# A change to a kernel

A Trainium2 kernel in raw Bass. Each change is traced through the code before it is run; then its result is given, and at the end why.

## The inputs

From the reference program:

~~~python
kernel_name = 'mk_gnn_resnorm_d2_gnn_r32_a4d7d7'
~~~

The reference program's inputs, by name, type and shape:

~~~text
x: float32 [3125, 256]
src: int32 [53125]
dst: int32 [53125]
edge_attr_3: float32 [53125, 3]
L0_gnn_W1: float32 [256, 256]
L0_gnn_a_src1: float32 [4, 64]
L0_gnn_a_dst1: float32 [4, 64]
L0_gnn_b1: float32 [256]
L0_gnn_W2: float32 [256, 256]
L0_gnn_a_src2: float32 [1, 256]
L0_gnn_a_dst2: float32 [1, 256]
L0_gnn_b2: float32 [256]
L1_gnn_W: float32 [256, 256]
L1_gnn_a_src: float32 [8, 32]
L1_gnn_a_dst: float32 [8, 32]
L1_gnn_edge_W: float32 [256, 3]
L1_gnn_edge_b: float32 [256]
L1_gnn_bias: float32 [256]
~~~

## The kernel

This version passes the check below. Parts that the changes do not touch are left out, as marked.

~~~python
from contextlib import ExitStack
import concourse.bass as bass
from concourse import mybir
F32 = mybir.dt.float32
I32 = mybir.dt.int32
BF16 = mybir.dt.bfloat16
ALU = mybir.AluOpType
ACT = mybir.ActivationFunctionType
AX = mybir.AxisListType
P = 128
N = 3125
D = 256
E = 53125
BLOCKS = -(-N // P)
FULL = N // P
REST = N - FULL * P
TILES = -(-E // P)
SLOTS = TILES + BLOCKS - 1
B = 11
K = SLOTS // B
BPAD = 12
Q = SLOTS // 4
BIG = 1.0e30
FAR = 200000.0
RING = 3
EPS = 1e-5
SLOPE = 0.2
SEED = 4
GATHERS = ((0, 4), (4, 8), (8, B))
FACES = ((0, 2), (2, 4), (4, 6), (6, 8), (8, 10), (10, B))
G = len(FACES)
assert SLOTS == B * K and SLOTS == 4 * Q and Q <= P
HEADS = (4, 1, 8)
CH = tuple(D // h for h in HEADS)
COLS = (CH[0] + 2, CH[1] + 2, CH[2] + 1)
VALS = tuple(h * c for h, c in zip(HEADS, COLS))
ROW = tuple(v + h for v, h in zip(VALS, HEADS))
VMAX, RMAX = max(VALS), max(ROW)
SELF = (True, True, False)
META = tuple(h + 3 for h in HEADS)
EARLY = (1, 1, 4)
HOTS = ((0, 6), (6, B))
OWNER = ("AVAAVAAVAAV", "VAAAAAAAAAA", "VVVAPAPAPAP")
OWN = tuple({e: tuple(s for s in range(B) if o[s] == e) for e in "VAP"} for o in OWNER)
LEAD = (3, 2, 2)
TROW = 8
XPART = 4
PAIRS = (BLOCKS + 1) // 2
READY = (range(0, 8), range(8, 14), range(14, 20), range(20, BLOCKS))
NR = len(READY)
BIASED = 11
LATE = B // 2
FIRST = 3
AHEAD = 11
PEN_F, PEN_B, PEN_L, PEN_R, START = range(5)
AT = (
    dict(tops2=1, links=3, finish=5, mask=6, scores=7, tops=10, hot=4, load=5,
         link=5, exp=7, weights=8, hotT=(3, 4), copy=8,
         endsT=2, cols=4, weightsT=7, hotP=(1, 2), adst=6, scoresT=9),
    dict(tops2=0, links=1, finish=5, mask=6, scores=7, tops=10, hot=3, load=8,
         link=2, exp=7, weights=7, hotT=(0, 1), copy=7,
         endsT=1, cols=4, weightsT=7, hotP=(0, 1), adst=5, scoresT=8),
    dict(links=2, finish=5, mask=10, scores=5, tops=10, hot=7, load=7,
         link=3, exp=6, weights=8, hotT=(2, 6), copy=9,
         endsT=1, cols=4, weightsT=7, hotP=(1, 5), adst=3, scoresT=8),
)
def faces(k):
    if k == 0:
        late = ((6, 0), (7, 1), (8, 2), (9, 3), (10, 4), (10, 5))
        return [(i, 2, i) for i in range(G)] + [(p, 3, i) for p, i in late]
    return [(p, k + 3, i) for i, p in enumerate((0, 2, 4, 6, 8, 9))] if k + 3 < K else []
class Batch:
    def __init__(self, j, u):
        self.j, self.u = (j + u // RING), u % RING
        self.k = self.j * RING + self.u
    def after(self, n):
        return Batch(self.j, self.u + n)
def gat_kernel(nc, x, src, dst, edge_attr, w1, as1, ad1, b1, w2, as2, ad2, b2, w3, as3, ad3, edge_w, edge_b, b3, out):
    ctx = ExitStack()
    with ctx:
        def sb(name, shape, dt=F32):
            return ctx.enter_context(nc.sbuf_tensor(name, shape, dt))
        def dram(name, shape, dt=F32):
            return nc.dram_tensor(name, shape, dt, kind="Internal").ap()
        def sem(name):
            return ctx.enter_context(nc.semaphore(name))
# ... lines 87 to 114 left out
        seg = sb("seg", [8 * B, P])
        expT = sb("expT", [8 * B, 2, P])
        runs = sb("runs", [1, 2, 8 * (B + 1)])
        linkrow = sb("linkrow", [1, 2, 8 * B])
        rise = sb("rise", [1, 8])
        drop = sb("drop", [1, 8])
        scale = sb("scale", [2, 8])
        wgt = sb("wgt", [P, RING, 8 * B])
        prod = sb("prod", [P, 2, 2 * D])
        dots = sb("dots", [P, RING, 8, B])
        wts = [sb(f"wts{l}", [P, 2, D + 2 * HEADS[l]]) for l in range(3)]
        bias = sb("bias", [P, 3, D])
        edgew3 = sb("edgew3", [30, D], BF16)
        ident = sb("ident", [P, P])
        identb = sb("identb", [P, P], BF16)
        pidx = sb("pidx", [P, 1])
# ... lines 131 to 135 left out
        def tile(*shape):
            n = 1
            for d in shape:
                n *= d
            at[0] += n
            t = flat[:, at[0] - n:at[0]]
            if len(shape) == 1:
                return t
            return t.rearrange("p (u c) -> p u c", u=shape[0]) if len(shape) == 2 else t.rearrange(
                "p (u c n) -> p u c n", u=shape[0], c=shape[1])
        qz = qzr[:, :].rearrange("p (i b h) -> p i b h", i=3, b=BLOCKS)
# ... lines 147 to 161 left out
        def part(at, n, p=Q):
            return late[0:p, at:at + n]
        flg = part(0, 4 * 5 * P).rearrange("p (c t e) -> p c t e", c=4, t=5)
        attr_g = part(2560, 1536).rearrange("p (c e j) -> p c e j", c=4, j=3)
# ... lines 166 to 179 left out
        dead = sums[:, 2 * TILES:3 * TILES]
        slot_gt = sums[0:BLOCKS - 1, 1248:1248 + K * BPAD]
        slot_gt2 = sums[0:BLOCKS - 1, 1728:1728 + SLOTS]
        siota = sums[0:BLOCKS - 1, 2168:2168 + K * BPAD]
        siota2 = sums[0:BLOCKS - 1, 2648:2648 + SLOTS]
        counts = sums[:, 3088:3088 + 2 * (BLOCKS - 1)].rearrange("p (i b) -> p i b", i=2)
        bounds = sums[:, 3224:3224 + BLOCKS - 1]
        bound = sums[0:BLOCKS - 1, 3250:3251]
        within = sums[0:BLOCKS - 1, 3251:3252]
        misc = sums[:, 3140:3220]
        lastx, firstx = sums[0:Q, 3188:3193], sums[0:Q, 3196:3201]
        beside = sums[0:Q, 3204:3212].rearrange("p (t c) -> p t c", t=2)
        wide_id = sums[:, 6212:6212 + 3 * P]
        tail_i = sums[0:1, 3300:3300 + 2 * P].bitcast(I32)
        tail_f = sums[0:1, 3600:3600 + 3 * P]
        car1 = sums[0:Q, 5700:6212].rearrange("p (c e) -> p c e", c=4)
        w3in = sums[:, 4000:4000 + 2 * D].rearrange("p (c n) -> p c n", c=2)
        wprod = sums[:, 4600:4600 + 2 * D].rearrange("p (c n) -> p c n", c=2)
        bank = [ctx.enter_context(nc.psum_tensor(f"bank{i}", [P, 512], F32)) for i in range(8)]
        ps_hot, ps_T, ps_e = bank[0], bank[1], bank[2]
        ps_hotb = [[bank[i][:, :].bitcast(BF16) for i in two] for two in ((0, 7), (0, 7), (0, 0))]
        AD, WT, QT, FAC = 0, 264, 352, 440
        ps_left, ps_right = ps_T[0:1, 256:256 + 8 * (B + 1)], ps_T[0:1, 352:352 + 8 * B]
        ps_col = ps_T[0:8 * B, 440:442]
        ps_sum = ([bank[i] for i in (3, 4, 5, 6)], [bank[i] for i in (3, 4, 5, 6)], [bank[i] for i in (3, 4)])
        ps_enc = bank[5]
        ps_hdst = [bank[i] for i in (6, 7)]
        ps_yT = [[bank[i] for i in two] for two in ((3, 4), (0, 7), (0, 7))]
        ps_y = [[bank[i] for i in two] for two in ((5, 6), (1, 2), (1, 2))]
        names = (
            "hot hotp hotT "
            "ad sc1 sc2 sc3 sc "
            "scT scp top0 topf top "
            "endp runl runr "
            "link col seg1 seg "
            "rdrop rrise rscale fac resc "
            "diff exp mask wp w fresh "
            "mulv mula mulp agg add "
            "facep encp enc prod dot "
            "yTp yT yp tval tad biased "
            "h1 h2 h3 "
            "selfq selfz selfr selfm selfx selfa e5 e6 e7 ex e8 "
            "self2 sum stat aggr std rst shf scl norm norm2").split()
        ev = {n: sem("ev_" + n) for n in names}
        s_passed = {}
        s_x = [sem(f"s_x{i}") for i in range(FULL // XPART)]
        s_pad = sem("s_pad")
        s_w = sem("s_w")
        s_late = sem("s_late")
        s_apad = sem("s_apad")
        s_avec = [sem(f"s_avec{l}") for l in range(3)]
# ... lines 231 to 244 left out
        def need(eng, name, count):
            if isinstance(count, int) and count <= 0:
                return
            eng.wait_ge(ev[name], count + SEED)
        def need_apart(eng, *waits):
            for w, c in waits:
                if isinstance(w, str):
                    need(eng, w, c)
                else:
                    eng.wait_ge(w, c)
                if not isinstance(c, int):
                    eng.sem_inc(s_passed[eng], 1)
        def seeded(eng, which):
            for n in which.split():
                eng.sem_inc(ev[n], SEED)
        def done(inst, name):
            return inst.then_inc(ev[name], 1)
        def in_step(*steps, of=range(-BLOCKS, 2 * BLOCKS)):
            for i in of:
                for body, ahead in steps:
                    if 0 <= i + ahead < BLOCKS:
                        body(i + ahead)
        twos = [range(j, min(j + 2, BLOCKS)) for j in range(0, BLOCKS, 2)]
        def table_written(eng, l):
            for u in range(TROW):
                eng.wait_ge(s_tab[l][u], 16 * len(range(u, BLOCKS, TROW)))
        def weighted(eng, l, k, s):
            e = OWNER[l][s]
            before = sum(K * len(OWN[i][e]) for i in range(l))
            need(eng, {"V": "mulv", "A": "mula", "P": "mulp"}[e],
                 before + k * len(OWN[l][e]) + OWN[l][e].index(s) + 1)
        def own(l, b):
            if l == 1:
                return selfs[1][:, b, 0:D].unsqueeze(1)
            return selfs[0][:, b, :].rearrange("p (h c) -> p h c", h=HEADS[0])[:, :, 0:CH[0]]
        def blocks_done(l, blocks):
            return l * K * B + TILES + blocks[-1]
        def ready_after(t, s):
            return [g for g, r in enumerate(READY) if r[-1] + 1 < BLOCKS and t.k * B + s + 1 == TILES + r[-1]]
        def sum_bank(l, t, s):
            return ps_sum[l][(t.k * B + s) % len(ps_sum[l])]
        def links_left(t, H):
            return chain[0:1, t.u, 0:H * (B + 1)]
        def links_right(t, H):
            return chain[0:1, t.u, 8 * (B + 1):8 * (B + 1) + H * B]
        def batches(eng, body):
            for k in range(K):
                body(Batch(k // RING, k % RING), K - k)
        def block_regs(eng, tag):
            return [[eng.alloc_register(f"{tag}{u}_{i}") for i in range(B)] for u in range(RING)]
        MARKS = {}
        block = ctx.enter_context(nc.Block())
        @block.vector
        def _(dve):
            s_passed[dve] = sem("s_passed_dve")
            v = nc.vector
            seeded(dve, "hot sc1 sc2 sc3 sc top0 topf top runl runr fresh rdrop seg1 seg diff mask "
                        "resc mulv add prod dot tad biased h3 selfq selfz selfr e5 e6 e7 e8 sum stat aggr rst shf norm")
            regs = block_regs(dve, "blk_dve")
            step = [0]
            def ch(inst):
                step[0] += 1
                inst.then_inc(p_dve, 1)
                dve.wait_ge(p_dve, step[0])
                return step[0]
            def mark(name):
                MARKS[name] = step[0]
            def ones_cols(l):
                H, V, C = HEADS[l], COLS[l], CH[l]
                for u in range(TROW):
                    ch(v.memset(trow[:, u, 0:H * V].rearrange("p (h c) -> p h c", h=H)[:, :, C:V], 1.0))
            ones_cols(0)
            mark("ONES_DONE")
            def products(l):
                H = HEADS[l]
                dve.wait_ge(s_avec[l], 32)
                for i in range(2):
                    ch(v.tensor_tensor(wprod, wts[l][:, :, 0:D],
                                       avec[l][:, i, :].unsqueeze(1).to_broadcast([P, 2, D]), ALU.mult))
                    ch(v.tensor_reduce(wts[l][:, :, D + i * H:D + (i + 1) * H],
                                       wprod.rearrange("p c (h n) -> p c h n", h=H), AX.X, ALU.add))
# ... lines 326 to 414 left out
            def edge_parts():
                dve.wait_ge(s_got[2], 16 * 4)
                parts = [attr_p[:, i, :, :, :].rearrange("p c j e -> p (c j) e") for i in range(3)]
                left = attr_r.rearrange("p (n e) -> p n e", e=P)
                ch(v.tensor_copy(left.rearrange("p (c j) e -> p c j e", c=4), attr_g.rearrange("p c e j -> p c j e")))
                ch(v.tensor_copy(parts[0], left))
                ch(v.tensor_tensor(left, left, parts[0], ALU.subtract))
                ch(v.tensor_copy(parts[1], left))
                ch(v.tensor_tensor(parts[2], left, parts[1], ALU.subtract))
            def edge_weights():
                dve.wait_ge(s_late, 16 * 5)
                ch(v.tensor_copy(edgew_p[:, 0, :], edgew[:, :]))
                ch(v.tensor_tensor(edgewr[:, :], edgew[:, :], edgew_p[:, 0, :], ALU.subtract))
                ch(v.tensor_copy(edgew_p[:, 1, :], edgewr[:, :]))
                ch(v.tensor_tensor(edgew_p[:, 2, :], edgewr[:, :], edgew_p[:, 1, :], ALU.subtract))
                mark("PARTS_DONE")
            def statistics(blocks, first):
                for b in blocks:
                    need(dve, "sum", first + b + 1)
                    done(v.bn_stats(stats[:, b % 2, :], nodes[:, b, :]), "stat")
                for b in blocks:
                    need(dve, "stat", first + b + 1)
                    done(v.bn_aggr(meanvar[:, b, :], stats[:, b % 2, :]), "aggr")
            def inverse(blocks, first):
                i = (first // BLOCKS) * PAIRS + blocks[0] // 2 + 1
                need(dve, "std", i)
                r = rstd[:, blocks[0]:blocks[-1] + 1]
                done(v.reciprocal(r, r), "rst")
                need(dve, "rst", i)
                return r
# ... lines 445 to 457 left out
            def last_weights(g):
                lo, hi = READY[g][0], READY[g][-1] + 1
                n = 2 * NR + g + 1
                need(dve, "add", blocks_done(2, READY[g]))
                z = sums[:, 0:BLOCKS * VALS[2]].rearrange("p (b h c) -> p b h c", b=BLOCKS, h=8)[:, lo:hi, :, CH[2]]
                done(v.tensor_scalar(zr[:, lo:hi, :], z, 1e-10, None, ALU.max), "selfz")
                need(dve, "selfz", n)
                done(v.reciprocal(zr[:, lo:hi, :], zr[:, lo:hi, :]), "selfr")
            def closing(two):
                r = inverse(two, BLOCKS)
                done(v.scalar_tensor_tensor(shift[:, two[0]:two[-1] + 1], meanvar[:, two[0]:two[-1] + 1, 0],
                                            -1.0, r, ALU.mult, ALU.mult), "shf")
            def heads(t):
                return t.rearrange("p (h c) -> p h c", h=HEADS[0])
            def front(b):
                need(dve, "selfa", b + 1)
                t = own(0, b)
                done(v.tensor_tensor(t, t, qz[:, 2, b, 0:HEADS[0]].unsqueeze(2).to_broadcast([P, HEADS[0], CH[0]]),
                                     ALU.mult), "e5")
            def front2(b):
                need(dve, "e5", b + 1)
                done(v.tensor_tensor(own(0, b), own(0, b), heads(bias[:, 0, :]), ALU.add), "e6")
            def residual(b):
                need(dve, "self2", b + 1)
                done(v.scalar_tensor_tensor(nodes[:, b, :], selfs[1][:, b, 0:D], qz[:, 2, b, 0:1],
                                            nodes[:, b, :], ALU.mult, ALU.add), "sum")
            def residual2(b):
                need(dve, "scl", b + 1)
                a = sums[:, b * VALS[2]:(b + 1) * VALS[2]].rearrange("p (h c) -> p h c", h=8)[:, :, 0:CH[2]]
                t = nodes[:, b, :].rearrange("p (h c) -> p h c", h=8)
                done(v.tensor_tensor(t, t, a, ALU.add), "sum")
            def elu(b):
                need(dve, "ex", b + 1)
                need(dve, "yTp", BLOCKS + b - 2)
                done(v.scalar_tensor_tensor(heads(yin[:, b % 3, :]), heads(expo[:, b % 3, :]), -1.0, own(0, b),
                                            ALU.add, ALU.max), "e8")
            def own_rows(of):
                in_step((front, 3), (front2, 2), (elu, 0), of=of)
            def normalise(b):
                done(v.tensor_scalar(nodes[:, b, :], nodes[:, b, :], meanvar[:, b, 0:1], rstd[:, b:b + 1],
                                     ALU.subtract, ALU.mult), "norm")
            def normal_rows(two):
                inverse(two, 0)
                for b in two:
                    normalise(b)
            def split3(b):
                need(dve, "h2", b + 1)
                done(v.tensor_tensor(hnode3[:, b, 2, :], hdiff[:, b % 3, :], hnode3[:, b, 1, :], ALU.subtract), "h3")
            for l in range(3):
                H, C, V, VV = HEADS[l], CH[l], COLS[l], VALS[l]
# ... lines 508 to 551 left out
                def hot(t, l=l):
                    kk = l * K + t.k
                    need(dve, "hotp", 2 * (kk - 2))
                    need(dve, "ad", kk - 2)
                    if l == 2:
                        need(dve, "encp", (t.k - 2) * G)
                    dve.wait_ge(s_early[l][t.u], (t.j + 1) * (16 * EARLY[l]))
                    done(v.tensor_scalar(onehotT[:, t.u, :], locb[:, t.u, :], pidx[:, :], None, ALU.is_equal), "hot")
                def scores(t, l=l, H=H, VV=VV):
# ... lines 561 to 569 left out
                    else:
                        need(dve, "w", kk)
                    done(v.tensor_reduce(ad, ps_e[:, AD:AD + 24 * B].rearrange("p (s i n) -> p s n i", s=B, i=3)[:, :, 0:n, :],
                                         AX.X, ALU.add), "sc1")
                    need(dve, "sc1", kk + 1)
                    dve.wait_ge(s_rows[l][t.u], (t.j + 1) * (16 * B))
                    if not SELF[l]:
                        done(v.tensor_tensor(sc, rows[:, t.u, :, VV:VV + H], ad[:, :, 0:H], ALU.add), "sc2")
                        return
                    done(v.tensor_copy(score[:, 1, 0:H * B].rearrange("p (h s) -> p s h", h=H), ad[:, :, H:n]), "sc2")
                    done(v.tensor_tensor(sc, rows[:, t.u, :, VV:VV + H], ad[:, :, 0:H], ALU.add), "sc3")
# ... lines 581 to 584 left out
                def tops(t, l=l, H=H):
                    kk = l * K + t.k
                    R = H * B
# ... lines 588 to 599 left out
                def tops2(t, l=l, H=H):
                    kk = l * K + t.k
                    R = H * B
                    need(dve, "topf", kk + 1)
                    need(dve, "endp", kk)
                    done(v.tensor_tensor_scan(top[0:R, 2, ::-1], flags[0:R, t.u, PEN_B, ::-1], top[0:R, 1, ::-1],
                                              -BIG, ALU.add, ALU.max), "top")
# ... lines 607 to 622 left out
                def finish_tops(t, l=l, H=H):
                    kk = l * K + t.k
                    R = H * B
# ... lines 626 to 630 left out
                                                seg[0:R, :], ALU.add, ALU.max), "seg")
                    need(dve, "seg", kk + 1)
                    need(dve, "wp", kk)
                    n = 2 if SELF[l] else 1
                    done(v.tensor_tensor(expT[0:R, 0:n, :], scoreT[0:R, 0:n, :],
                                         seg[0:R, :].unsqueeze(1).to_broadcast([R, n, P]), ALU.subtract), "diff")
                def mask(t, l=l, H=H):
                    kk = l * K + t.k
                    R = H * B
                    need(dve, "exp", kk + 1)
                    done(v.tensor_tensor(expT[0:R, 1, :], expT[0:R, 1, :], flags[0:R, t.u, START, :], ALU.mult),
                         "mask")
                def rescale(t, left, l=l, H=H, V=V, VV=VV):
                    kk = l * K + t.k
                    if left > 1:
                        need(dve, "ad", kk + 2)
                    need(dve, "fac", kk + 1)
                    need(dve, "w", kk + 1)
                    need(dve, "add", kk * B)
                    b = dve.snap(regs[t.u][0], min_val=0, max_val=BLOCKS - 1)
                    s = sums[:, bass.ds(b * VV, VV)].rearrange("p (h c) -> p h c", h=H)
                    done(v.tensor_tensor(s, s, ps_e[:, FAC:FAC + H].unsqueeze(2).to_broadcast([P, H, V]), ALU.mult),
                         "resc")
                def mul(t, s, l=l, H=H, V=V):
                    need(dve, "w", l * K + t.k + 1)
                    n = V - 1 if SELF[l] else V
                    r = rows[:, t.u, s, 0:H * V].rearrange("p (h c) -> p h c", h=H)[:, :, 0:n]
                    w = wgt[:, t.u, 0:H * B].rearrange("p (h s) -> p h s", h=H)[:, :, s:s + 1]
                    done(v.tensor_tensor(r, r, w.to_broadcast([P, H, n]), ALU.mult), "mulv")
                def add(t, s, l=l, VV=VV):
                    kk = l * K + t.k
                    b = dve.snap(regs[t.u][s], min_val=0, max_val=BLOCKS - 1)
                    a = sums[:, bass.ds(b * VV, VV)]
                    need(dve, "agg", kk * B + s + 1)
                    if s:
                        need(dve, "add", kk * B + s)
                    else:
                        need(dve, "resc", kk + 1)
                    done(v.tensor_tensor(a, a, sum_bank(l, t, s)[:, 0:VV], ALU.add), "add")
                def dot(t, i):
                    n = t.k * G + i
                    lo, hi = FACES[i]
                    w = (hi - lo) * D
                    need(dve, "enc", n + 1)
                    need(dve, "encp", n + 1)
                    done(v.tensor_tensor(prod[:, i % 2, 0:w], prod[:, i % 2, 0:w], ps_hdst[i % 2][:, 0:w], ALU.mult),
                         "prod")
                def dot2(t, i):
                    n = t.k * G + i
                    lo, hi = FACES[i]
                    need(dve, "prod", n + 1)
                    if i == 0:
                        need(dve, "scT", l * K + t.k - 2)
                    done(v.tensor_reduce(dots[:, t.u, :, lo:hi].rearrange("p h s -> p s h"),
                                         prod[:, i % 2, 0:(hi - lo) * D].rearrange("p (s h c) -> p s h c", h=8, c=CH[2]),
                                         AX.X, ALU.add), "dot")
                def bias_add(b, l=l):
                    if b == 0:
                        need(dve, "yTp", (1 if l == 0 else 3) * BLOCKS)
                    done(v.tensor_tensor(nodes[:, b, :], nodes[:, b, :], bias[:, 1 if l == 0 else 2, :], ALU.add), "biased")
                def load(t):
                    dve.load(regs[t.u], blk[0:1, bass.ds(t.k * BPAD, B)])
# ... lines 693 to 716 left out
                def period(t, left, l=l):
# ... lines 718 to 722 left out
                    for s in range(B):
                        if l == 2 and left > 2 and s == AT[l]["tops"]:
                            tops(n2)
                        if left > 1:
# ... lines 727 to 732 left out
                            if s == AT[l]["mask"] and SELF[l]:
                                mask(n1)
                        if s + LEAD[l] in OWN[l]["V"]:
                            mul(t, s + LEAD[l])
                        if left > 1 and s + LEAD[l] - B in OWN[l]["V"]:
                            mul(n1, s + LEAD[l] - B)
                        if s == AT[l]["hot"]:
# ... lines 740 to 778 left out
                def dots_of(t, *groups):
                    for i in groups:
                        dot(t, i)
                        dot2(t, i)
# ... lines 783 to 838 left out
        def _(sp):
# ... lines 840 to 864 left out
            def edge_tables():
                sp.wait_ge(p_dve, MARKS["FLAGS_DONE"])
                sp.dma_start(flags_d.rearrange("(c q) f -> q c f", c=4),
                             flg.rearrange("p c t e -> p c (t e)")).then_inc(s_flag, 16)
                sp.wait_ge(p_dve, MARKS["CHAIN_DONE"])
                with nc.allow_non_contiguous_dma(reason="short runs, once"):
                    sp.dma_start(chain_d.rearrange("t (c q) -> q t c", c=4),
                                 misc[0:Q, 40:48].rearrange("p (t c) -> p t c", t=2)).then_inc(s_flag, 16)
                sp.wait_ge(p_dve, MARKS["CARRY_DONE"])
                for i, v in enumerate((car, car1)):
                    sp.dma_start(carry_d[:, i, :].rearrange("(c q) e -> q c e", c=4), v).then_inc(s_flag, 16)
            def edge_features():
                sp.wait_ge(p_dve, MARKS["PARTS_DONE"])
                for i in range(3):
                    for j in range(3):
                        sp.dma_start(attrT_d[3 * i + j, :].rearrange("(c q e) -> q c e", c=4, q=Q),
                                     attr_p[:, i, :, j, :]).then_inc(s_parts, 16)
                        sp.dma_start(edgew3[9 * i + 3 * j:9 * i + 3 * j + 3, :], edgew_p[0:3, i, :]
                                     ).then_inc(s_parts, 16)
                    sp.dma_start(edgew3[27 + i:28 + i, :], edgew_p[3:4, i, :]).then_inc(s_parts, 16)
            for l in range(3):
                H = HEADS[l]
                def early(t, l=l):
                    if t.k >= RING:
                        need(sp, "hot", l * K + t.k - 2)
                        if l == 2:
                            need(sp, "encp", (t.k - 2) * G)
                    sp.dma_start(locb[:, t.u, :], loc_d[t.k * B * P:(t.k + 1) * B * P].partition_broadcast(P)
                                 ).then_inc(s_early[l][t.u], 16)
                    if l == 2:
                        for i in range(3):
                            sp.dma_start(attrT[9 * i:9 * i + 9, t.u, :], attrT_d[:, t.k * B * P:(t.k + 1) * B * P]
                                         ).then_inc(s_early[l][t.u], 16)
# ... lines 898 to 910 left out
                def self_rows(l=l):
                    if l == 0:
                        sp.wait_ge(s_parts, 16 * 21)
                    else:
                        need(sp, "e8", BLOCKS)
                    table_written(sp, l)
                    w = VALS[0] if l == 0 else D + 1
                    sp.dma_start(selfs[l], table[l].rearrange("(b p) c -> p b c", p=P)[:, :, 0:w]).then_inc(s_self[l], 16)
                def write(b, u, l=l):
                    need(sp, "tval", l * BLOCKS + b + 1)
                    sp.dma_start(table[l][b * P:(b + 1) * P, :], trow[:, u, 0:ROW[l]]).then_inc(s_tab[l][u], 16)
                def first_metas(l=l):
                    if l == 2:
                        sp.wait_ge(p_pool, 25)
                    for k in range(RING):
                        early(Batch(0, k))
                        meta(Batch(0, k))
# ... lines 928 to 956 left out
        def _(pool):
# ... lines 958 to 966 left out
            g.iota(bound, [[0, 1]], base=P - int(FAR), channel_multiplier=P,
                   allow_small_or_imprecise_dtypes=True).then_inc(p_pool, 1)
            g.memset(ident[:, :], 0.0).then_inc(p_pool, 1)
            g.memset(tail_f[:, :], 0.0).then_inc(p_pool, 1)
            g.memset(nodes[:, FULL, :], 0.0).then_inc(p_pool, 1)
# ... lines 972 to 997 left out
            def tiles(to, frm, got):
                for c in range(4):
                    g.indirect_dma_start(out=to(c), out_offset=None, in_=frm,
                                         in_offset=bass.IndirectOffsetOnAxis(ap=tcol[0:Q, c:c + 1], axis=0)
                                         ).then_inc(got, 16)
# ... lines 1003 to 1013 left out
            def split1(b):
                need(pool, "tval", 2 * BLOCKS + b + 1)
                need(pool, "h3", b - 2)
                h_ = trow[:, b % TROW, 0:VALS[2]].rearrange("p (h c) -> p h c", h=8)[:, :, 0:CH[2]]
                done(g.tensor_tensor(hdiff[:, b % 3, :].rearrange("p (h c) -> p h c", h=8), h_,
                                     hnode3[:, b, 0, :].rearrange("p (h c) -> p h c", h=8), ALU.subtract), "h1")
            for l in range(3):
# ... lines 1021 to 1034 left out
                def gather(t, l=l):
                    old = not isinstance(t.j, int) or t.k >= RING
                    for lo, hi in GATHERS:
                        if old:
                            need_apart(pool, ("agg", (t.k + (l * K - 3)) * B + hi))
                        for s in range(lo, hi):
                            g.indirect_dma_start(out=rows[:, t.u, s, 0:ROW[l]], out_offset=None, in_=table[l],
                                                 in_offset=bass.IndirectOffsetOnAxis(ap=index_all[:, t.k * B + s:t.k * B + s + 1], axis=0)
                                                 ).then_inc(s_rows[l][t.u], 16)
                for k in range(RING):
                    gather(Batch(0, k))
                def mul(t, s, l=l):
                    H, V = HEADS[l], COLS[l]
                    n = V - 1 if SELF[l] else V
                    need(pool, "w", l * K + t.k + 1)
                    r = rows[:, t.u, s, 0:H * V].rearrange("p (h c) -> p h c", h=H)[:, :, 0:n]
                    w = wgt[:, t.u, 0:H * B].rearrange("p (h s) -> p h s", h=H)[:, :, s:s + 1]
                    done(g.tensor_tensor(r, r, w.to_broadcast([P, H, n]), ALU.mult), "mulp")
                def self_mul(b, l=l):
                    H = HEADS[l]
                    t = own(l, b)
                    done(g.tensor_tensor(t, t, qz[:, 0, b, 0:H].unsqueeze(2).to_broadcast([P, H, CH[l]]),
                                         ALU.mult), "selfm")
                def self_add(b, l=l):
                    need(pool, ("selfm", "selfx")[l], b + 1)
                    t = own(l, b)
                    a = sums[:, b * VALS[l]:(b + 1) * VALS[l]].rearrange("p (h c) -> p h c", h=HEADS[l])[:, :, 0:CH[l]]
                    done(g.tensor_tensor(t, t, a, ALU.add), ("selfa", "self2")[l])
                def scale2(b):
                    t = sums[:, b * VALS[2]:(b + 1) * VALS[2]].rearrange("p (h c) -> p h c", h=8)[:, :, 0:CH[2]]
                    done(g.tensor_tensor(t, t, zr[:, b, :].unsqueeze(2).to_broadcast([P, 8, CH[2]]), ALU.mult), "scl")
# ... lines 1066 to 1083 left out
                def period(t, left, l=l):
                    for s in OWN[l]["P"]:
                        mul(t, s)
                    if left > 3:
                        gather(t.after(3))
                    if left == 2:
                        finished(0)
# ... lines 1091 to 1097 left out
        def _(act):
            s_passed[act] = sem("s_passed_act")
            a = nc.scalar
            def fetch(i):
                lo, hi = i * XPART, (i + 1) * XPART
                nc.scalar.dma_start(nodes[:, lo:hi, :], x[lo * P:hi * P, :].rearrange("(b p) f -> p b f", p=P)
                                    ).then_inc(s_x[i], 16)
                if hi == FULL:
                    nc.scalar.dma_start(nodes[0:REST, FULL, :], x[FULL * P:N, :]).then_inc(s_x[i], 16)
# ... lines 1107 to 1112 left out
            def clip(b):
                need(act, "e6", b + 1)
                need(act, "ex", b - 2)
                done(a.activation(work3[:, b % 3, :].rearrange("p (h c) -> p h c", h=HEADS[0]), own(0, b), ACT.Relu,
                                  scale=-1.0), "e7")
            def exponent(b):
                need(act, "e7", b + 1)
                need(act, "e8", b - 2)
                done(a.activation(expo[:, b % 3, :], work3[:, b % 3, :], ACT.Exp, scale=-1.0), "ex")
            def turned(l, b):
                base = l * BLOCKS
                need(act, "yp", base + b - 2)
                need(act, "yTp", base + b + 1)
                done(a.copy(yT[:, b % 3, :, :].rearrange("p c n -> p (c n)"), ps_yT[l][b % 2][:, 0:2 * P]), "yT")
            def store(l, b):
                H, C, V, base = HEADS[l], CH[l], COLS[l], l * BLOCKS
                need(act, "yp", base + b + 1)
                if b >= TROW:
                    act.wait_ge(s_tab[l][b % TROW], 16 * (b // TROW))
                row, y = trow[:, b % TROW, :], ps_y[l][b % 2]
                a.copy(ntab[:, b, 0:2 * H], y[:, D:D + 2 * H])
                if l == 2:
                    need(act, "h1", b - TROW + 1)
                    a.copy(hnode3[:, b, 0, :], y[:, 0:D])
                a.copy(row[:, H * V:H * V + H], y[:, D:D + H])
                done(a.copy(row[:, 0:H * V].rearrange("p (h c) -> p h c", h=H)[:, :, 0:C],
                            y[:, 0:D].rearrange("p (h c) -> p h c", h=H)), "tval")
            def deviation(blocks, first):
                need(act, "aggr", first + blocks[-1] + 1)
                done(a.activation(rstd[:, blocks[0]:blocks[-1] + 1], meanvar[:, blocks[0]:blocks[-1] + 1, 1],
                                  ACT.Sqrt, bias=eps[:, :]), "std")
            def split2(b):
                need(act, "h1", b + 1)
                done(a.copy(hnode3[:, b, 1, :], hdiff[:, b % 3, :]), "h2")
            def rows_on(l, of):
                if l == 1:
                    in_step((clip, 4), (exponent, 3), (lambda b: turned(1, b), 1), (lambda b: store(1, b), 0), of=of)
                    return
                for i in of:
                    in_step((lambda b: b % 2 == 0 and deviation(twos[b // 2], 0), 3), (lambda b: turned(2, b), 1),
                            (lambda b: store(2, b), 0), of=(i,))
                    for b in range(max(0, min(2 * (i - B + 5), i - 3)), max(0, min(2 * (i - B + 6), i - 2))):
                        if i > B - 6 and b < BLOCKS:
                            split2(b)
            for l in range(3):
                H, C, V = HEADS[l], CH[l], COLS[l]
# ... lines 1159 to 1166 left out
                    def more(b):
                        if b % XPART == 0 and (b // XPART + 2) * XPART < FULL:
                            fetch(b // XPART + 2)
# ... lines 1170 to 1177 left out
                def hotT(t, g, l=l):
                    kk = l * K + t.k
                    lo, hi = HOTS[g]
                    need(act, "hotp", 2 * kk + g + 1)
                    need(act, "agg", (kk - 2) * B)
                    done(a.copy(onehot[:, t.u, lo:hi, :].rearrange("p s e -> p (s e)"),
                                ps_hotb[l][g][:, 0:(hi - lo) * P]), "hotT")
                def scores(t, l=l, H=H):
                    kk = l * K + t.k
                    n = 2 if SELF[l] else 1
                    need(act, "scT", kk + 1)
                    done(a.copy(scoreT[0:H * B, 0:n, :].rearrange("p a e -> p (a e)"),
                                ps_T[0:H * B, 0:n * P]), "scp")
                def link(t, l=l, H=H):
                    kk = l * K + t.k
                    need(act, "runr", kk + 1)
                    need(act, "col", kk)
                    to = [linkrow[0:1, i, 0:H * B].rearrange("p (h s) -> p h s", h=H) for i in range(2)]
                    a.copy(to[0], runs[0:1, 0, 0:H * (B + 1)].rearrange("p (h s) -> p h s", h=H)[:, :, 0:B])
                    done(a.copy(to[1][:, :, 0:B - 1], runs[0:1, 1, 0:H * B].rearrange("p (h s) -> p h s", h=H)[:, :, 1:]),
                         "link")
                def rescale(t, l=l, H=H):
                    kk = l * K + t.k
                    need(act, "rdrop", kk + 1)
                    need(act, "rscale", kk)
                    done(a.activation(rise[0:1, 0:H], drop[0:1, 0:H], ACT.Relu), "rrise")
                    need(act, "rrise", kk + 1)
                    need(act, "fac", kk)
                    done(a.activation(scale[0:1, 0:H], rise[0:1, 0:H], ACT.Exp, scale=-1.0), "rscale")
                def expw(t, l=l, H=H):
                    kk = l * K + t.k
                    n = 2 if SELF[l] else 1
                    need(act, "diff", kk + 1)
                    done(a.activation(expT[0:H * B, 0:n, :], expT[0:H * B, 0:n, :], ACT.Exp), "exp")
                def weights(t, l=l, H=H, V=V):
                    kk = l * K + t.k
                    need(act, "wp", kk + 1)
                    if SELF[l]:
                        a.copy(rows[:, t.u, :, 0:H * V].rearrange("p s (h c) -> p h s c", h=H)[:, :, :, V - 1],
                               ps_e[:, QT:QT + H * B].rearrange("p (h s) -> p h s", h=H))
                    done(a.copy(wgt[:, t.u, 0:H * B], ps_e[:, WT:WT + H * B]), "w")
                def mul(t, s, l=l, H=H, V=V):
                    need(act, "w", l * K + t.k + 1)
                    n = V - 1 if SELF[l] else V
                    for h in range(H):
                        r = rows[:, t.u, s, h * V:h * V + n]
                        i = a.activation(r, r, ACT.Copy, scale=wgt[:, t.u, h * B + s:h * B + s + 1])
                    done(i, "mula")
                def encode(t, i):
                    n = t.k * G + i
                    w = (FACES[i][1] - FACES[i][0]) * D
                    need(act, "facep", n + 1)
                    need(act, "dot", n - 1)
                    done(a.activation(prod[:, i % 2, 0:w], ps_enc[:, 0:w], ACT.Relu), "enc")
                def period(t, left, l=l):
                    n1, n2 = t.after(1), t.after(2)
                    plan = faces(t.k) if l == 2 else []
                    for s in range(B):
                        if left > 1:
                            if s == AT[l]["link"]:
                                link(n1)
                                rescale(n1)
                            if s == AT[l]["exp"]:
                                expw(n1)
                            if s == AT[l]["weights"]:
                                weights(n1)
                        if left > 2 and s == AT[l]["copy"]:
                            scores(n2)
                        for p, k, i in plan:
                            if p == s:
                                encode(Batch(k // RING, k % RING), i)
                        if s + LEAD[l] in OWN[l]["A"]:
                            mul(t, s + LEAD[l])
                        if left > 1 and s + LEAD[l] - B in OWN[l]["A"]:
                            mul(n1, s + LEAD[l] - B)
                        if left > 2 and s in AT[l]["hotT"]:
# ... lines 1254 to 1261 left out
                def self_scale(b):
                    for i, r in enumerate(READY):
                        if b == r[0]:
                            need(act, "selfq", NR + i + 1)
                    if b == 0:
                        act.wait_ge(s_self[1], 16)
                    done(a.activation(selfs[1][:, b, 0:D], selfs[1][:, b, 0:D], ACT.Copy, scale=qz[:, 0, b, 0:1]), "selfx")
                def encodes(t, *groups):
                    for i in groups:
                        encode(t, i)
# ... lines 1272 to 1293 left out
                for s in range(LEAD[l]):
                    if s in OWN[l]["A"]:
                        mul(t0, s)
                if l == 2:
# ... lines 1298 to 1311 left out
        def _(pe):
            s_passed[pe] = sem("s_passed_pe")
            m = nc.tensor
            seeded(pe, "hotp ad scT endp fac col wp agg facep encp yTp yp")
            regs = block_regs(pe, "blk_pe")
            pe.wait_ge(p_pool, 10)
            def boundaries():
                pe.wait_ge(p_dve, MARKS["COUNT_DONE"])
                m.matmul(ps_hot[0:BLOCKS - 1, 0:TILES], counts[:, 0, :], dst_allf, start=True, stop=True).then_inc(p_pe, 1)
                m.matmul(ps_e[0:BLOCKS - 1, 0:1], counts[:, 1, :], ones[:, :], start=True, stop=True).then_inc(p_pe, 1)
            def slot_blocks():
                pe.wait_ge(p_dve, MARKS["GT_DONE"])
                m.matmul(ps_T[0:1, 0:K * BPAD], ones[0:BLOCKS - 1, :], slot_gt, start=True, stop=True).then_inc(p_pe, 1)
                for c in range(4):
                    m.matmul(ps_hot[0:Q, c:c + 1], slot_gt2[:, c * Q:(c + 1) * Q], ones[0:BLOCKS - 1, :],
                             start=True, stop=True).then_inc(p_pe, 1)
            def turn_w3():
                pe.wait_ge(p_dve, MARKS["TILE_DONE"])
                pe.wait_ge(s_w, 32)
                for c in range(2):
                    for o in range(2):
                        m.transpose(bank[0][:, c * D + o * P:c * D + (o + 1) * P], w3in[:, o, c * P:(c + 1) * P],
                                    ident[:, :]).then_inc(p_pe, 1)
            def neighbours():
                pe.wait_ge(p_pool, 24)
                pe.wait_ge(p_dve, MARKS["KEY_DONE"])
                for i, (near, far, col) in enumerate(((-1, Q - 1, 0), (1, 1 - Q, 1))):
                    edge = (lastx, firstx)[i]
                    o = ps_e[0:Q, 8 + 4 * i:12 + 4 * i]
                    m.matmul(o, wide_id[0:Q, P + near:P + near + Q], edge[:, 1 - col:5 - col], start=True, stop=False
                             ).then_inc(p_pe, 1)
                    m.matmul(o, wide_id[0:Q, P + far:P + far + Q], edge[:, col:4 + col], start=False, stop=True
                             ).then_inc(p_pe, 1)
            def sources():
                pe.wait_ge(p_dve, MARKS["SRC_DONE"])
                for c in range(4):
                    m.transpose(bank[7][:, c * Q:(c + 1) * Q], srcf[:, c, :], ident[0:Q, 0:Q]).then_inc(p_pe, 1)
            between = {4: turn_w3, 15: neighbours, 16: sources}
            boundaries()
            slot_blocks()
            def turn(l, b):
# ... lines 1353 to 1362 left out
                for c in range(2):
                    i = m.transpose(ps_yT[l][b % 2][:, c * P:(c + 1) * P], y[:, c * P:(c + 1) * P], ident[:, :])
                done(i, "yTp")
            def project(l, b):
                if l == 0 and b == 0:
                    pe.wait_ge(p_dve, MARKS["W0_DONE"])
                need(pe, "yT", l * BLOCKS + b + 1)
                need(pe, "tval", l * BLOCKS + b - 1)
                for c in range(2):
                    i = m.matmul(ps_y[l][b % 2][:, 0:D + 2 * HEADS[l]], yT[:, b % 3, c, :], wts[l][:, c, :],
                                 start=(c == 0), stop=(c == 1))
                done(i, "yp")
                if l == 0 and b in between:
                    between[b]()
            def rows_through(l, of):
                in_step((lambda b: turn(l, b), 1), (lambda b: project(l, b), 0), of=of)
            for l in range(3):
                H, C, V, VV = HEADS[l], CH[l], COLS[l], VALS[l]
# ... lines 1381 to 1384 left out
                def hot(t, g, l=l):
                    kk = l * K + t.k
                    if g == 0:
                        need(pe, "hot", kk + 1)
                    need(pe, "hotT", 2 * kk + g - (1 if l < 2 else 0))
                    lo, hi = HOTS[g]
                    for s in range(lo, hi):
                        r = m.transpose(ps_hotb[l][g][:, (s - lo) * P:(s - lo + 1) * P], onehotT[:, t.u, s * P:(s + 1) * P],
                                        identb[:, :])
                    done(r, "hotp")
                def adst(t, l=l, H=H):
                    kk = l * K + t.k
                    need(pe, "hot", kk + 1)
                    need(pe, "w", kk - 1)
                    need(pe, "resc", kk - 1)
                    need(pe, "sc1", kk)
                    for s in range(B):
                        b = pe.snap(regs[t.u][s], min_val=0, max_val=BLOCKS - 1)
                        r = m.matmul(ps_e[:, AD + s * 24:AD + (s + 1) * 24], onehotT[:, t.u, s * P:(s + 1) * P],
                                     dtab3[:, bass.ds(b, 1), :, :].rearrange("p a i n -> p (a i n)"),
                                     start=True, stop=True)
                    done(r, "ad")
                def scoresT(t, l=l, H=H):
                    kk = l * K + t.k
                    if not SELF[l]:
                        need(pe, "diff", kk)
                        need(pe, "dot", (t.k + 1) * G)
                        m.matmul(ps_T[0:H * B, 0:P], dots[:, t.u, :, :].rearrange("p h s -> p (h s)"), ident[:, :],
                                 start=True, stop=False)
                        need(pe, "sc2", kk + 1)
                        done(m.matmul(ps_T[0:H * B, 0:P], score[:, 0, 0:H * B], ident[:, :], start=False, stop=True), "scT")
                        return
                    need_apart(pe, ("sc", kk + 1), ("diff", kk))
                    for i in range(2 if SELF[l] else 1):
                        r = m.transpose(ps_T[0:H * B, i * P:(i + 1) * P], score[:, i, 0:H * B], ident[:, :])
                    done(r, "scT")
                def endsT(t, l=l, H=H):
                    kk = l * K + t.k
                    need(pe, "runr", kk)
                    need(pe, "fresh", l + 1)
                    need(pe, "top", kk + 1)
                    left = ps_left[:, 0:H * (B + 1)].rearrange("p (h s) -> p h s", h=H)
                    m.matmul(left[:, :, 0], ones[0:1, :], runs[0:1, 0, 0:H * (B + 1)].rearrange(
                        "p (h s) -> p h s", h=H)[:, :, B], start=True, stop=True)
                    m.transpose(left[:, :, 1:], top[0:H * B, 2, P - 1:P],
                                ident[0:H * B, 0:H * B])
                    r = m.transpose(ps_right[:, 0:H * B], top[0:H * B, 2, 0:1], ident[0:H * B, 0:H * B])
                    done(r, "endp")
                def cols(t, l=l, H=H):
                    kk = l * K + t.k
                    need_apart(pe, ("link", kk + 1))
                    for i in range(2):
                        r = m.matmul(ps_col[0:H * B, i:i + 1], linkrow[0:1, i, 0:H * B], ones[0:1, :], start=True, stop=True)
                    done(r, "col")
                def factor(t, l=l, H=H):
                    kk = l * K + t.k
                    need(pe, "rscale", kk + 1)
                    need(pe, "resc", kk)
                    need(pe, "w", kk)
                    need(pe, "sc1", kk + 1)
                    m.matmul(ps_e[:, FAC:FAC + H], carry[:, t.u, :], scale[:, 0:H],
                             start=True, stop=True).then_inc(ev["fac"], 1)
                def weightsT(t, l=l, H=H):
                    kk = l * K + t.k
                    need_apart(pe, ("exp", kk + 1), ("w", kk))
                    if l == 2 and 0 < t.k < K - 1:
                        need(pe, "sc1", kk + 2)
                    m_ = m.transpose(ps_e[:, WT:WT + H * B], expT[0:H * B, 0, :], ident[0:H * B, 0:H * B])
                    if SELF[l]:
                        need_apart(pe, ("mask", kk + 1))
                        m_ = m.transpose(ps_e[:, QT:QT + H * B], expT[0:H * B, 1, :], ident[0:H * B, 0:H * B])
                    done(m_, "wp")
                def sum_slot(t, s, l=l, VV=VV):
                    i = (l * K + t.k) * B + s
                    if s == 0:
                        need(pe, "hotT", 2 * (l * K + t.k) + 2)
                    weighted(pe, l, t.k, s)
                    need(pe, "add", i + 1 - len(ps_sum[l]))
                    done(m.matmul(sum_bank(l, t, s)[:, 0:VV], onehot[:, t.u, s, :], rows[:, t.u, s, 0:VV],
                                  start=True, stop=True), "agg")
                def encode(t, i):
                    n = t.k * G + i
                    if i == 0:
                        pe.wait_ge(s_early[2][t.u], (t.j + 1) * 16 * EARLY[2])
                        need(pe, "hot", 2 * K + t.k + 1)
                    need(pe, "enc", n)
                    lo, hi = FACES[i]
                    for s in range(lo, hi):
                        r = m.matmul(ps_enc[:, (s - lo) * D:(s - lo + 1) * D], attrT[:, t.u, s * P:(s + 1) * P],
                                     edgew3[:, :], start=True, stop=True)
                    done(r, "facep")
                    need(pe, "prod", n - 1)
# ... lines 1477 to 1484 left out
                def load(t):
                    pe.load(regs[t.u], blk[0:1, bass.ds(t.k * BPAD, B)])
# ... lines 1487 to 1564 left out
_INS = ("x", "src", "dst", "edge_attr_3", "L0_gnn_W1", "L0_gnn_a_src1", "L0_gnn_a_dst1", "L0_gnn_b1", "L0_gnn_W2",
        "L0_gnn_a_src2", "L0_gnn_a_dst2", "L0_gnn_b2", "L1_gnn_W", "L1_gnn_a_src", "L1_gnn_a_dst", "L1_gnn_edge_W",
        "L1_gnn_edge_b", "L1_gnn_bias")
def kernel(**inputs):
# ... lines 1569 to 1573 left out
    for name in _INS:
        a = np.ascontiguousarray(inputs[name])
        arrays[f"in_{name}"] = a
        args.append(nc.dram_tensor(f"in_{name}", a.shape, mybir.dt.from_np(a.dtype), kind="ExternalInput").ap())
    out = nc.dram_tensor("out", (N, D), F32, kind="ExternalOutput").ap()
    gat_kernel(nc, *args, out)
    r = run_bass_kernel_spmd(nc, [arrays], core_ids=[0])
    return r.results[0]["out"]
~~~

## The check

Each version is built for the chip and then run in the instruction-level simulator with its race detector on. The run must end, and the outputs must be finite and agree with the reference within bounds. A version can fail by a data race, a semaphore race, a deadlock, NaN or inf, wrong values, a read of memory that it has not written, or a refusal by the build. The simulator fills memory that was never written with NaN and refuses most reads of bytes that still belong to an earlier tile.

## Change 1, to the kernel above

~~~diff
--- before.py
+++ after.py
@@ -40,7 +40,7 @@
 META = tuple(h + 3 for h in HEADS)
 EARLY = (1, 1, 4)
 HOTS = ((0, 6), (6, B))
-OWNER = ("AVAAVAAVAAV", "VAAAAAAAAAA", "VVVAPAPAPAP")
+OWNER = ("AVAAVAAVAAV", "VAAAAAAAAAA", "VAVAPAPAPAP")
 OWN = tuple({e: tuple(s for s in range(B) if o[s] == e) for e in "VAP"} for o in OWNER)
 LEAD = (3, 2, 2)
 TROW = 8
@@ -201,8 +201,12 @@
         AD, WT, QT, FAC = 0, 264, 352, 440
         ps_left, ps_right = ps_T[0:1, 256:256 + 8 * (B + 1)], ps_T[0:1, 352:352 + 8 * B]
         ps_col = ps_T[0:8 * B, 440:442]
-        ps_sum = ([bank[i] for i in (3, 4, 5, 6)], [bank[i] for i in (3, 4, 5, 6)], [bank[i] for i in (3, 4)])
+        ps_sum = ([bank[i] for i in (3, 4, 5)], [bank[i] for i in (3, 4, 5, 6)], [bank[i] for i in (3, 4)])
         ps_enc = bank[5]
+        def weight_bank(l, t):
+            if l == 0:
+                return bank[6][:, t.k % 2 * HEADS[0] * B:(t.k % 2 + 1) * HEADS[0] * B]
+            return ps_e[:, WT:WT + HEADS[l] * B]
         ps_hdst = [bank[i] for i in (6, 7)]
         ps_yT = [[bank[i] for i in two] for two in ((3, 4), (0, 7), (0, 7))]
         ps_y = [[bank[i] for i in two] for two in ((5, 6), (1, 2), (1, 2))]
@@ -652,10 +656,11 @@
                     done(v.tensor_tensor(s, s, ps_e[:, FAC:FAC + H].unsqueeze(2).to_broadcast([P, H, V]), ALU.mult),
                          "resc")
                 def mul(t, s, l=l, H=H, V=V):
-                    need(dve, "w", l * K + t.k + 1)
+                    need(dve, "wp" if l == 0 else "w", l * K + t.k + 1)
                     n = V - 1 if SELF[l] else V
                     r = rows[:, t.u, s, 0:H * V].rearrange("p (h c) -> p h c", h=H)[:, :, 0:n]
-                    w = wgt[:, t.u, 0:H * B].rearrange("p (h s) -> p h s", h=H)[:, :, s:s + 1]
+                    w = weight_bank(l, t) if l == 0 else wgt[:, t.u, 0:H * B]
+                    w = w.rearrange("p (h s) -> p h s", h=H)[:, :, s:s + 1]
                     done(v.tensor_tensor(r, r, w.to_broadcast([P, H, n]), ALU.mult), "mulv")
                 def add(t, s, l=l, VV=VV):
                     kk = l * K + t.k
@@ -1215,7 +1220,7 @@
                     if SELF[l]:
                         a.copy(rows[:, t.u, :, 0:H * V].rearrange("p s (h c) -> p h s c", h=H)[:, :, :, V - 1],
                                ps_e[:, QT:QT + H * B].rearrange("p (h s) -> p h s", h=H))
-                    done(a.copy(wgt[:, t.u, 0:H * B], ps_e[:, WT:WT + H * B]), "w")
+                    done(a.copy(wgt[:, t.u, 0:H * B], weight_bank(l, t)), "w")
                 def mul(t, s, l=l, H=H, V=V):
                     need(act, "w", l * K + t.k + 1)
                     n = V - 1 if SELF[l] else V
@@ -1449,7 +1454,9 @@
                     need_apart(pe, ("exp", kk + 1), ("w", kk))
                     if l == 2 and 0 < t.k < K - 1:
                         need(pe, "sc1", kk + 2)
-                    m_ = m.transpose(ps_e[:, WT:WT + H * B], expT[0:H * B, 0, :], ident[0:H * B, 0:H * B])
+                    if l == 0:
+                        need(pe, "mulv", (t.k - 1) * len(OWN[0]["V"]))
+                    m_ = m.transpose(weight_bank(l, t), expT[0:H * B, 0, :], ident[0:H * B, 0:H * B])
                     if SELF[l]:
                         need_apart(pe, ("mask", kk + 1))
                         m_ = m.transpose(ps_e[:, QT:QT + H * B], expT[0:H * B, 1, :], ident[0:H * B, 0:H * B])
~~~

### Trace

1. The diff, hunk by hunk.
 - `OWNER[2]`: slot 1 of layer 2 moves from V to A. It touches `mulv` and `mula` counts and `rows` slot 1.
 - `ps_sum[0]`: four banks become three (3, 4, 5).
 - New `weight_bank(l, t)`: for layer 0 a 44-column half of bank 6, chosen by `t.k % 2`; otherwise `ps_e` at WT.
 - DVE `mul`: in layer 0 it waits on `wp` instead of `w` and reads the weights from bank 6 instead of `wgt`.
 - ACT `weights`: the copy into `wgt` reads `weight_bank`.
 - PE `weightsT`: layer 0 gains a wait on `mulv` at `(t.k - 1) * 4`, and the first transpose writes `weight_bank`.

2. Layer 2 ownership. "VAVAPAPAPAP" gives V = (0, 2), A = (1, 3, 5, 7, 9), P = (4, 6, 8, 10). With LEAD 2, ACT issues slot 1 of the next batch at s=10 through `s + LEAD[l] - B`, then slots 3, 5, 7, 9 of it at s = 1, 3, 5, 7. That is ascending order, as the `OWN[l][e].index(s) + 1` in `weighted` assumes. For batch 0 the loop `for s in range(LEAD[l])` covers slot 1. The ACT `weights(n1)` call sits at s=8, before s=10, so `need(act, "w", ...)` has its producer earlier on the same queue. The totals before layer 2 do not change. Nothing is wrong here.

3. Three sum banks. N=3125 gives BLOCKS=25, TILES=416, SLOTS=440, K=40. Slot i uses bank i % 3, and the wait is `add` >= i - 2. For i=3 the wait is 1, so the add of slot 0, the earlier user of bank 3, has finished. For i=200 the wait is 198, covering slot 197. For i=439 it is 437, covering slot 436. Each reuse is closed.

4. Does the layer boundary break, as 440 is not a multiple of 3? Layer 1 slot 0 uses bank 3 and waits for `add` >= 437, but bank 3 was last used by slot 438, whose add makes the count 439. The wait alone is too weak. However, layer 1 first needs `weighted`, hence `w`, hence gathered rows of `table[1]`. Those rows come from projected nodes whose sums include `blocks_done(0, ...)` = 416 + 24 = 440 for the last block. The printed `table_written` covers the tables, and `self_rows` shows the same dependence through `e8`; `finished` is partly left out. The data dependence requires all layer 0 adds, so no fault follows from this.

5. Who else uses bank 6? `ps_y[0]` is banks 5 and 6 during the layer 0 projection, `ps_sum[1]` includes it in layer 1, and `ps_hdst` uses it in layer 2. The layer 0 stores read `ps_y` before `tval`, the table DMA, the gathers and the first `sc2`, all ahead of the first `exp`. Layer 2 begins far later by the same chain. Summation no longer touches bank 6 in layer 0. Columns 0:44 and 44:88 fit one bank, and the DVE instruction has a single PSUM input, so the operand is legal.

6. Are the bytes of one half safe? `weightsT` of batch k writes half k % 2, last used by batch k-2. It waits `mulv` >= (k-1)*4, which completes every multiplication of batches 0..k-2, and `w` >= k, which completes the ACT copies through k-1. For k=2 that is `mulv` 4; for k=39 it is 152. At address granularity the half is closed.

7. Is the bank safe? The Trainium skill's PSUM page says that two different engines on one bank and quadrant collide even at disjoint columns, and that a ScalarE read against a VectorE read counts too. The waits around `ps_e` follow that rule: DVE `rescale` reads FAC and yet waits `ad` at kk+2 and `w` at kk+1, which concern other columns. PE `factor` waits on `sc1` and `w` in the same way.

8. PE write against DVE read in bank 6. OWN[0]["V"] = (1, 4, 7, 10), LEAD 3. In the period of batch t, DVE multiplies slot 4 at s=1, slot 7 at s=4, slot 10 at s=7, and slot 1 of n1 at s=9. PE runs `weightsT(n1)` at s=7. With t.k=4 and n1=5, PE waits `exp` 6, `w` 5 and `mulv` >= 16, which is batches 0..3 complete. Batch 4's slot 10 is the 20th multiplication, so 16 does not cover it. The `exp` wait does reach back to DVE's `diff` from `finish_tops` at s=5, covering slots 1, 4 and 7, but slot 10 is issued at s=7, after it. In the other direction DVE's slot 10 waits `wp` for batch 4, not 5, and `mask` waits only on `exp`, which precedes the transpose. Does the transpose's own place on PE help? PE's `sum_slot(t, 10)` is the consumer of that multiplication, and nothing printed places it before `weightsT` at s=7. So the PE write to half 1 of bank 6 and the DVE read of half 0 are unordered, in periods 0 through 38.

9. ACT read against DVE read. Both ACT's `a.copy(wgt..., weight_bank(l, t))` and DVE's `mul(n1, 1)` start from `wp` at kk+1. Formerly `w` put the DVE after the ACT copy. In middle periods a `scores(n2)` wait on `w` may restore the order, its branch being partly left out. With left == 2 there is no n2, so batch 39's slot 1 multiplication has no printed `w` wait before it. ACT first copies QT and then reads bank 6, while DVE may be reading the same bank.

10. Remaining checks. DVE's `n = V - 1` = 65 columns, and ACT's weight column is index 65, so `rows` bytes stay disjoint. `mulv` and `wp` are both seeded. The new PE wait asks for batch k-2 work already issued by DVE, so no cycle appears.

11. Weighing. Values, counts and half reuse are right on any order that avoids the bank. The fault is bank 6 shared by PE, ACT and DVE with waits written for columns: step 8 recurs in nearly every layer 0 period, and step 9 adds a read pair at the tail. Layer 0 comes first, so a PSUM bank conflict between unordered accesses is the forecast.

Verdict before the run: it fails with a data race (chance of passing: 9 in 100).

### Result

The version failed with a data race.

~~~text
PsumBankConflict: PSUM bank conflict (core 0): DVE READ(bank6) and the earlier Activation READ(bank6) both use PSUM bank 6, partitions 0-31, and nothing orders them: the earlier instruction is Activation instruction #125 and engine DVE is only synchronized with Activation instructions through #123.
Prior Instruction I-30869 : ACT TensorCopy out=[dt.float32@wgt_set:[[264, 128], [1, 44]]] in=[dt.float32@bank6_set:[[512, 128], [1, 44]]]  update:S[ev_w]++1
Current Instruction I-340 : DVE TensorTensor wait:S[ev_wp]>=5 out=[dt.float32@rows_set+272:[[8976, 128], [66, 4], [1, 65]]] in=[dt.float32@rows_set+272:[[8976, 128], [66, 4], [1, 65]], dt.float32@bank6_set+1:[[512, 128], [11, 4], [0, 65]]] op=AluOpType.mult  update:S[ev_mulv]++1
~~~

## Trying a fix

Step 9 found it: DVE #I-340, `ev_wp` >= 5 (SEED plus 1), multiplies batch 0 slot 1 beside ACT #125's `wgt` copy, so batch 0 suffers too. DVE must wait `w`; for step 8, `weightsT` must wait for all earlier multiplications, since no bank is spare.

~~~diff
--- before.py
+++ after.py
@@ -657,5 +657,5 @@
                          "resc")
                 def mul(t, s, l=l, H=H, V=V):
-                    need(dve, "wp" if l == 0 else "w", l * K + t.k + 1)
+                    need(dve, "w", l * K + t.k + 1)
                     n = V - 1 if SELF[l] else V
                     r = rows[:, t.u, s, 0:H * V].rearrange("p (h c) -> p h c", h=H)[:, :, 0:n]
@@ -1456,5 +1456,5 @@
                         need(pe, "sc1", kk + 2)
                     if l == 0:
-                        need(pe, "mulv", (t.k - 1) * len(OWN[0]["V"]))
+                        need(pe, "mulv", t.k * len(OWN[0]["V"]))
                     m_ = m.transpose(weight_bank(l, t), expT[0:H * B, 0, :], ident[0:H * B, 0:H * B])
                     if SELF[l]:
~~~

Every DVE read of bank 6 now follows its batch's ACT copy, and PE writes the bank only after all earlier DVE and ACT reads. The new risk is a cycle: `weightsT(n1)` at s=7 waits for slot 10, issued by DVE at s=7. That multiplication needs only the current batch's `w`, and the printed `mask` before it needs only `exp`. The left-out `scores(n2)` call likely follows it, so a pass is likely. Chance of passing: 83 in 100.

The patched version passed the check.

The patched version passed, so both waits together cure the fault in the check; it was not run on a chip. Neither hunk was tested alone, and the order of `scores(n2)` remains a guess at left-out lines. The patch gives up DVE's start on `wp` ahead of ACT's copy, and PE's refill of one half while DVE reads the other. Three sum banks and the direct PSUM read stay.

## Why change 1 failed

The deciding rule is the Trainium skill's PSUM page's: two engines may not use one bank and quadrant at once, two reads included. Before the change, DVE's `need(dve, "w", ...)` put its multiplication after ACT's copy, and the multiplication read `wgt` in SBUF, so it never touched the bank of the weights. A chip would be harmed when the two reads overlap: the run completes with status 1004, and colliding readers mostly get wrong data.

The trace in hindsight. The forecast was right. Step 9 decided it: it names the ACT read against the DVE read, both released by `wp`, under the rule of step 7. It missed the place that the run reports. Step 11 says step 9 "adds a read pair at the tail"; the reported pair is batch 0, slot 1, in the first batch of layer 0, not batch 39. The run stopped before batch 39, so the tail pair is neither shown nor refuted.

Step 11 also gave first weight to step 8's PE write against DVE's slot 10, which the message does not show. Step 8's counts hold (16 covers batches 0 to 3, slot 10 of batch 4 is the 20th), but PE's `period` is left out and the failing run stopped before that pair. The patched version closes it, as `weightsT` there waits for `mulv` >= 4k. Step 9's middle-period doubt about `scores` stays open.

To carry over. When a consumer on another engine is moved from an SBUF copy to the PSUM bank that the copy reads, check that a wait still orders the two reads, whichever goes first, since two engines' reads of one bank and quadrant conflict. Start that check at the first batch.
